# A change to a kernel

A Trainium2 kernel in raw Bass. Each change is traced through the code before it is run; then its result is given, and at the end why.

## The inputs

The reference program's inputs, by name, type and shape:

~~~text
x: float32 [100000, 32]
src: int32 [25000]
dst: int32 [25000]
edge_attr_16: float32 [25000, 16]
edge_weight: float32 [25000]
L0_gnn_kernel: float32 [16, 1024]
L0_gnn_bias: float32 [1024]
L1_gnn_W1: float32 [64, 32]
L1_gnn_b1: float32 [32]
L1_gnn_gamma1: float32 [32]
L1_gnn_beta1: float32 [32]
L1_gnn_W2: float32 [32, 32]
L1_gnn_b2: float32 [32]
L1_gnn_gamma2: float32 [32]
L1_gnn_beta2: float32 [32]
L3_gnn_beta: float32 [1]
L3_gnn_W1: float32 [32, 64]
L3_gnn_b1: float32 [64]
L3_gnn_W2: float32 [64, 32]
L3_gnn_b2: float32 [32]
~~~

## The kernel

This version passes the check below. Parts that the changes do not touch are left out, as marked.

~~~python
import concourse.bass as bass
from concourse import mybir
from contextlib import ExitStack
FP32 = mybir.dt.float32
I32 = mybir.dt.int32
ALU = mybir.AluOpType
ACT = mybir.ActivationFunctionType
AX = mybir.AxisListType
P = 128
D = 32
BOND = 16
H2 = 2 * D
LN_EPS = 1e-05
BN_EPS = 1e-05
MSG_EPS = 1e-07
BIG = 1e38
NOWHERE = 1 << 20
def gnn(nc, x, src, dst, attr, weight, bond_k, bond_b, w1a, b1a, g1a, be1a, w1b, b1b, g1b, be1b,
        beta3, w3a, b3a, w3b, b3b, out):
    NODES = x.shape[0]
    EDGES = src.shape[0]
    TILES = -(-EDGES // (P * 4)) * 4
    SLOTS = P * TILES
    QUADS = TILES // 4
    FULL_P = EDGES // TILES
    REST = EDGES - FULL_P * TILES
    assert FULL_P == P - 1 and 0 < REST < TILES
    SORT_C = 256
    SORT_N = P * SORT_C
    ID_BITS = SORT_N.bit_length() - 1
    HALF = NODES // 2
    LIFT = 1 << (23 - ID_BITS)
    CH = 4
    CT = TILES // CH
    ROW = 20
    LAST_N = -(-NODES // P) * P
    XROWS = 71
    XCH = (NODES // P) // XROWS
    assert XCH * XROWS == NODES // P
    XLEFT = NODES - P * XCH * XROWS
    LOOP = 8
    LOOPS = QUADS // LOOP
    assert LOOPS * LOOP == QUADS - 1
    ctx = ExitStack()
    with ctx:
        def sb(name, shape, dt=FP32):
            return ctx.enter_context(nc.sbuf_tensor(name, shape, dt))
        def pb(name, shape, dt=FP32):
            return ctx.enter_context(nc.psum_tensor(name, shape, dt))
        def sem(name):
            return ctx.enter_context(nc.semaphore(name))
        def dram(name, shape, dt=FP32):
            return nc.dram_tensor(name, shape, dt, kind="Internal").ap()
        sorted_keys = dram("sorted_keys", (SORT_N + 2,))
        edge_rows = dram("edge_rows", (SLOTS, ROW))
        last_slot = dram("last_slot", (LAST_N, 1), I32)
        tables = [dram(f"table{n}", (SLOTS, D)) for n in range(5)]
        x_src = sb("x_src", [P, TILES, D])
        x_dst = sb("x_dst", [P, TILES, D])
        buf_a = sb("buf_a", [P, TILES, D])
        buf_b = sb("buf_b", [P, TILES, D])
        buf_c = sb("buf_c", [P, TILES, D])
        rows = sb("rows", [P, TILES, ROW])
        rows_i = rows[:, :, :].bitcast(I32)
        packed = buf_a[:, :, :].rearrange("p t d -> p (t d)")[:, 0:TILES * ROW].rearrange(
            "p (t r) -> p t r", r=ROW)
        packed_i = packed.bitcast(I32)
        attr_in = buf_b[:, :, 0:BOND]
        key_a = sb("key_a", [P, SORT_C])
        key_b = sb("key_b", [P, SORT_C])
        key_i = sb("key_i", [P, SORT_C], I32)
        key_t = sb("key_t", [P, SORT_C], I32)
# ... lines 73 to 76 left out
        COL_LEVELS = SORT_C.bit_length() - 2
        PART_LEVELS = ID_BITS - COL_LEVELS - 1
        PART_TURNS = P.bit_length() - 1
        sign_col = sb("sign_col", [P, COL_LEVELS, SORT_C])
        sign_part = sb("sign_part", [P, PART_LEVELS])
        zero1 = sb("zero1", [1, 1])
        key_here = sb("key_here", [P, TILES])
        key_prev = sb("key_prev", [P, TILES])
        key_next = sb("key_next", [P, TILES])
        row_index = sb("row_index", [P, TILES], I32)
        src_index = sb("src_index", [P, TILES], I32)
        dst_index = sb("dst_index", [P, TILES], I32)
        tail_index = sb("tail_index", [P, TILES], I32)
        slot_id = sb("slot_id", [P, TILES], I32)
        dst_last = sb("dst_last", [P, TILES], I32)
        weight_s = sb("weight_s", [P, TILES])
        goes_on = sb("goes_on", [P, TILES])
        goes_on_neg = sb("goes_on_neg", [P, TILES])
        not_tail = sb("not_tail", [P, TILES])
# ... lines 96 to 105 left out
        mean = sb("mean", [P, TILES])
        var = sb("var", [P, TILES])
        eps_c = sb("eps_c", [P, 1])
        ident = sb("ident", [P, P])
        ones = sb("ones", [P, P])
# ... lines 111 to 130 left out
        w_t = [sb(f"w_t{n}", [P, 2, P]) for n in range(2)]
        r_t = [sb(f"r_t{n}", [P, 2, P]) for n in range(2)]
        prod = sb("prod", [P, 2, BOND * D])
        x_ring = [sb(f"x_ring{n}", [P, XROWS * D]) for n in range(2)]
        ps_t = [pb(f"ps_t{n}", [P, 4, P]) for n in range(2)]
        ps_u = [pb(f"ps_u{n}", [P, 2, BOND * D]) for n in range(2)]
        ps_o = [pb(f"ps_o{n}", [P, 4, P]) for n in range(2)]
# ... lines 138 to 161 left out
        iotas = sem("iotas")
        ident_made = sem("ident_made")
        keys_blank = sem("keys_blank")
        src_in = sem("src_in")
        edges_blank = sem("edges_blank")
        edges_in = sem("edges_in")
        packed_done = sem("packed_done")
        rows_stored = sem("rows_stored")
        weights_in = sem("weights_in")
        blocks_blank = sem("blocks_blank")
        dve_step = sem("dve_step")
        bond_step = sem("bond_step")
        to_pe = sem("to_pe")
        from_pe = sem("from_pe")
        sorted_done = sem("sorted_done")
        sorted_stored = sem("sorted_stored")
        keys_back = sem("keys_back")
        src_known = sem("src_known")
        last_blank = sem("last_blank")
        last_filled = sem("last_filled")
        x_blank = sem("x_blank")
        got_rows = sem("got_rows")
        dst_known = sem("dst_known")
        got_dst = [sem(f"got_dst{c}") for c in range(CH)]
        got_xs = sem("got_xs")
        last_written = sem("last_written")
        got_last = sem("got_last")
        state_made = sem("state_made")
        state_stored = sem("state_stored")
        centred = sem("centred")
# ... lines 192 to 199 left out
        lin_used = sem("lin_used")
# ... lines 201 to 204 left out
        x_loaded = [sem(f"x_loaded{n}") for n in range(2)]
        x_added = sem("x_added")
        x_stored = [sem(f"x_stored{n}") for n in range(2)]
        out_rows = sem("out_rows")
        final_made = sem("final_made")
        block = ctx.enter_context(nc.Block())
        STEPS = 5
        STATES = 5
        def first_then_second(eng, first, second):
            if eng is None:
                for q in range(QUADS + 1):
                    if q < QUADS:
                        first(q, q % 2)
                    if q and (q % LOOP or q == QUADS):
                        second(q - 1, (q - 1) % 2)
                    elif q:
                        second(q - 1, (q - 1) % 2)
                return
            with eng.Fori(0, LOOPS) as i:
                for j in range(LOOP + 1):
                    if j < LOOP:
                        first(i * LOOP + j, j % 2)
                    if j:
                        second(i * LOOP + j - 1, (j - 1) % 2)
            first(QUADS - 1, (QUADS - 1) % 2)
            second(QUADS - 1, (QUADS - 1) % 2)
        def quad(buf, q):
            return buf[:, bass.ds(q * 4, 4), :].rearrange("p t d -> p (t d)")
        def chunk(buf, c):
            return buf[:, c * CT:(c + 1) * CT]
        def bcast(a, n):
            return a.unsqueeze(len(a.shape)).to_broadcast(list(a.shape) + [n])
        NORMS = [(buf_a, buf_b, var[:, :], D), (buf_a, buf_c, var[:, :], D), (buf_b, buf_c, var[:, :], D),
# ... lines 238 to 240 left out
        def _(sp):
            def by_edge(to, of):
                full = FULL_P * TILES
                yield sp.dma_start(to[0:FULL_P, 0:TILES], of[0:full].rearrange("(p t) k -> p t k", t=TILES))
                yield sp.dma_start(to[FULL_P:P, 0:REST], of[full:EDGES].unsqueeze(0))
            sp.wait_ge(keys_blank, 1)
            for load in by_edge(key_i[:, :].unsqueeze(2), src.unsqueeze(1)):
                load.then_inc(src_in, 16)
            sp.wait_ge(edges_blank, 1)
            for to, of in ((attr_in, attr), (key_prev[:, :].unsqueeze(2), weight.unsqueeze(1)),
                           (dst_index[:, :].unsqueeze(2), dst.unsqueeze(1))):
                for load in by_edge(to, of):
                    load.then_inc(edges_in, 16)
            sp.wait_ge(last_blank, 1)
            sp.dma_start(last_slot[:, 0].rearrange("(p t) -> p t", p=P),
                         buf_c[:, :, :].bitcast(I32).rearrange("p t d -> p (t d)")[:, 0:LAST_N // P])\
                .then_inc(last_filled, 16)
            sp.wait_ge(packed_done, 1)
            sp.dma_start(edge_rows.rearrange("(p t) r -> p t r", p=P), packed).then_inc(rows_stored, 16)
            sp.dma_start(sorted_keys[0:1].unsqueeze(0), zero1[:, :]).then_inc(sorted_stored, 16)
            sp.wait_ge(sorted_done, 1)
            sp.dma_start(sorted_keys[1:1 + SORT_N].rearrange("(p t) -> p t", p=P), key_sorted[:, :])\
                .then_inc(sorted_stored, 16)
            sp.wait_ge(sorted_stored, 32)
            for to, off in ((key_here, 1), (key_prev, 0), (key_next, 2)):
                sp.dma_start(to[:, :], sorted_keys[off:off + SLOTS].rearrange("(p t) -> p t", p=P))\
                    .then_inc(keys_back, 16)
            for n, buf in enumerate((x_src, x_src, buf_c, buf_c, x_src)):
                sp.wait_ge(state_made, n + 1)
                sp.dma_start(tables[n].rearrange("(p t) d -> p t d", p=P), buf[:, :, :])\
                    .then_inc(state_stored, 16)
            sp.wait_ge(state_stored, 16 * STATES)
        @block.scalar
        def _(act):
# ... lines 275 to 277 left out
            def x_rows(t, c):
                return t[0:P * XCH * XROWS, :].rearrange("(p c r) d -> c p (r d)", c=XCH, r=XROWS)[c]
            def load(c):
                if c >= 2:
                    act.wait_ge(x_stored[c % 2], 16 * (c // 2))
                act.dma_start(x_ring[c % 2][:, :], x_rows(x, c)).then_inc(x_loaded[c % 2], 16)
            load(0)
            for c in range(XCH):
                if c + 1 < XCH:
                    load(c + 1)
                act.wait_ge(x_added, c + 1)
                act.dma_start(x_rows(out, c), x_ring[c % 2][:, :]).then_inc(x_stored[c % 2], 16)
            left = x_ring[XCH % 2][0:XLEFT, 0:D]
            act.wait_ge(x_stored[XCH % 2], 16 * (XCH // 2))
            act.dma_start(left, x[P * XCH * XROWS:NODES, :]).then_inc(x_loaded[XCH % 2], 16)
            act.wait_ge(x_added, XCH + 1)
            act.dma_start(out[P * XCH * XROWS:NODES, :], left).then_inc(x_stored[XCH % 2], 16)
            def norm(k):
                of, to, root, count = NORMS[k]
                for c in range(CH):
                    act.wait_ge(centred, k * CH + c + 1)
                    act.activation(chunk(to, c), chunk(of, c), ACT.Square).then_inc(squared, 1)
                act.wait_ge(root_ready, k + 1)
                act.activation(root, root, ACT.Sqrt, bias=eps_c[:, :], scale=1.0 / count).then_inc(rooted, 1)
# ... lines 302 to 313 left out
            def hidden(q, s):
                act.wait_ge(hid_mm, q + 1)
                act.wait_ge(lin_mm, 3 * QUADS + q + 1)
                act.activation(r_t[s][:, :, :], ps_u[s][:, :, 0:P], ACT.Relu, bias=b3a_c[:, :])\
                    .then_inc(hid_done, 1)
            act.sem_inc(copied, 2)
            act.sem_inc(hid_done, 2)
            norm(0)
            first_then_second(act, copy_turned(0, 1), lambda q, s: None)
# ... lines 323 to 334 left out
        def _(gp):
            gp.iota(edge_id[:, 0:TILES], pattern=[[1, TILES]], base=0, channel_multiplier=TILES)\
                .then_inc(iotas, 1)
            gp.iota(edge_id[:, TILES:SORT_C], pattern=[[1, SORT_C - TILES]], base=SLOTS,
                    channel_multiplier=SORT_C - TILES).then_inc(iotas, 1)
            gp.iota(slot_id[:, :], pattern=[[1, TILES]], base=0, channel_multiplier=TILES).then_inc(iotas, 1)
            gp.iota(col_i[:, :], pattern=[[1, SORT_C]], base=0, channel_multiplier=0).then_inc(iotas, 1)
            gp.iota(part_i[:, :], pattern=[[1, 1]], base=0, channel_multiplier=1).then_inc(iotas, 1)
            gp.memset(ident[:, :], 0.0).then_inc(ident_made, 1)
            gp.memset(ones_full[:, :], 1.0).then_inc(ident_made, 1)
            gp.wait_ge(ident_made, 2)
            gp.affine_select(out=ident[:, :], in_=ident[:, :], compare_op=ALU.not_equal, fill=1.0, base=0,
                             pattern=[[-1, P]], channel_multiplier=1).then_inc(ident_made, 1)
            gp.affine_select(out=ones_full[:, :], in_=ones_full[:, :], compare_op=ALU.is_gt, fill=0.0,
                             base=FULL_P, pattern=[[0, P]], channel_multiplier=-1).then_inc(ident_made, 1)
            def gather(to, table, index, t, signal):
                gp.indirect_dma_start(out=to, out_offset=None, in_=table,
                                      in_offset=bass.IndirectOffsetOnAxis(ap=index[:, t:t + 1], axis=0),
                                      bounds_check=min(table.shape[0], NODES) - 1,
                                      oob_is_err=False).then_inc(signal, 16)
            def scatter(table, index, of, t, signal):
                gp.indirect_dma_start(out=table, in_=of, in_offset=None,
                                      out_offset=bass.IndirectOffsetOnAxis(ap=index[:, t:t + 1], axis=0),
                                      bounds_check=NODES - 1, oob_is_err=False).then_inc(signal, 16)
            gp.wait_ge(rows_stored, 16)
            gp.wait_ge(src_known, 1)
            for t in range(TILES):
                gather(rows[:, t, :], edge_rows, row_index, t, got_rows)
            gp.wait_ge(dst_known, 1)
            for t in range(TILES):
                gather(x_dst[:, t, :], x, dst_index, t, got_dst[t // CT])
            gp.wait_ge(x_blank, 1)
            for t in range(TILES):
                gather(x_src[:, t, :], x, src_index, t, got_xs)
            gp.wait_ge(last_filled, 16)
            for t in range(TILES):
                scatter(last_slot, tail_index, slot_id[:, t:t + 1], t, last_written)
            gp.wait_ge(last_written, 16 * TILES)
            for t in range(TILES):
                gather(dst_last[:, t:t + 1], last_slot, dst_index, t, got_last)
            gp.wait_ge(got_last, 16 * TILES)
            for n, buf in enumerate((x_dst, x_dst, buf_b, buf_b, x_dst)):
                gp.wait_ge(state_stored, 16 * (n + 1))
                for t in range(TILES):
                    gather(buf[:, t, :], tables[n], dst_last, t, got_dst[t // CT])
            gp.wait_ge(x_stored[0], 16 * (XCH // 2 + (XCH % 2)  + (1 - XCH % 2)))
            gp.wait_ge(x_stored[1], 16 * (XCH // 2 + XCH % 2))
            gp.wait_ge(final_made, 1)
            for t in range(TILES):
                scatter(out, tail_index, x_src[:, t, :], t, out_rows)
            gp.wait_ge(out_rows, 16 * TILES)
        @block.vector
        def _(v):
            steps = [0]
            def step(ins):
                steps[0] += 1
                ins.then_inc(dve_step, 1)
            def settle():
                v.wait_ge(dve_step, steps[0])
            def link(ins):
                step(ins)
                settle()
            small = [0]
            def pe_does():
                small[0] += 1
                v.sem_inc(to_pe, 1)
                v.wait_ge(from_pe, small[0])
            def over_t(a, n):
                return a.unsqueeze(1).to_broadcast([P, n, D])
            link(v.memset(key_i[:, :], NODES))
            v.sem_inc(keys_blank, 1)
            step(v.memset(attr_in, 0.0))
            step(v.memset(key_prev[:, :], 0.0))
            step(v.memset(dst_index[:, :], 0))
            step(v.memset(packed, 0.0))
            settle()
            v.sem_inc(edges_blank, 1)
            step(v.memset(buf_c[:, :, :].bitcast(I32), NOWHERE))
            step(v.memset(zero1[:, :], 0.0))
            step(v.memset(ones[:, :], 1.0))
            step(v.memset(eps_c[:, :], LN_EPS))
            step(v.memset(x_src[:, :, :], 0.0))
            for t in (bond_bd, w1s_bd, w1d_bd, w2_bd, w3a_bd, w3b_bd):
                step(v.memset(t[:, :], 0.0))
            settle()
            v.sem_inc(last_blank, 1)
            v.sem_inc(x_blank, 1)
            v.sem_inc(blocks_blank, 1)
            v.sem_inc(bond_step, STEPS)
            v.sem_inc(lin_used, 2)
            v.wait_ge(iotas, 5)
            v.wait_ge(src_in, 32)
            link(v.tensor_copy(key_a[:, :], key_i[:, :]))
            link(v.tensor_scalar(key_b[:, :], key_a[:, :], float(HALF), None, ALU.is_ge))
            link(v.tensor_scalar(key_t[:, :], key_a[:, :], float(HALF), None, ALU.is_lt))
            link(v.scalar_tensor_tensor(key_a[:, :], key_b[:, :], -float(HALF), key_a[:, :], ALU.mult, ALU.add))
            link(v.tensor_scalar(key_i[:, :], key_a[:, :], float(LIFT), None, ALU.add))
            link(v.tensor_scalar(key_i[:, :], key_i[:, :], ID_BITS, None, ALU.logical_shift_left))
            link(v.tensor_scalar(key_t[:, :], key_t[:, :], 31, None, ALU.logical_shift_left))
# ... lines 434 to 441 left out
                                     ALU.mult, ALU.add))
            v.wait_ge(edges_in, 16 * 6)
            step(v.tensor_copy(packed[:, :, 0:BOND], attr_in))
            step(v.tensor_copy(packed[:, :, BOND], key_prev[:, :]))
            step(v.tensor_copy(packed_i[:, :, BOND + 1], dst_index[:, :]))
            settle()
            v.sem_inc(packed_done, 1)
            pair = [key_a, key_b]
# ... lines 450 to 462 left out
            def turn_keys():
                pe_does()
                link(v.tensor_copy(pair[1][:, :], ps_key))
                pair.reverse()
# ... lines 467 to 493 left out
            step(v.tensor_scalar(prev, here, half_bit, None, ALU.logical_shift_right))
            step(v.tensor_scalar(nxt, here, (1 << half_bit) - 1, None, ALU.bitwise_and))
            settle()
            link(v.tensor_scalar(src_index[:, :], prev, float(-HALF), float(HALF - LIFT), ALU.mult, ALU.add))
            link(v.tensor_tensor(src_index[:, :], src_index[:, :], nxt, ALU.add))
            v.sem_inc(src_known, 1)
            step(v.scalar_tensor_tensor(tail_index[:, :], not_tail[:, :], float(NOWHERE), src_index[:, :],
                                        ALU.mult, ALU.add))
# ... lines 502 to 513 left out
            link(v.tensor_copy(wide[:, :], from_next[:, 0:1].to_broadcast([P, D])))
            pe_does()
            link(v.tensor_copy(whole_next[:, :], ps_small[0:D, :]))
            v.wait_ge(weights_in, 16 * len(weight_loads))
            link(v.tensor_scalar(rb3a[:, :], b3a_c[0:H2, :], 0.0, None, ALU.max))
            link(v.tensor_copy(rb3a_w[:, :], rb3a[:, :].to_broadcast([H2, P])))
            pe_does()
            link(v.tensor_copy(idle_row[:, :], ps_small[:, 0:D]))
            for c in range(XCH):
                v.wait_ge(x_loaded[c % 2], 16 * (c // 2 + 1))
                ring = x_ring[c % 2][:, :].rearrange("p (r d) -> p r d", d=D)
                link(v.tensor_tensor(ring, ring, over_t(idle_row[:, :], XROWS), ALU.add))
                v.sem_inc(x_added, 1)
            v.wait_ge(x_loaded[XCH % 2], 16 * (XCH // 2 + 1))
            left = x_ring[XCH % 2][0:XLEFT, 0:D]
            link(v.tensor_tensor(left, left, idle_row[0:XLEFT, :], ALU.add))
            v.sem_inc(x_added, 1)
            v.wait_ge(got_rows, 16 * TILES)
            step(v.tensor_copy(dst_index[:, :], rows_i[:, :, BOND + 1]))
            step(v.tensor_copy(weight_s[:, :], rows[:, :, BOND]))
            settle()
            v.sem_inc(dst_known, 1)
            def layer_norm(k, of, passes=None):
                to, sq, _, _ = NORMS[k]
                for c in range(CH):
                    if passes:
                        v.wait_ge(got_dst[c], 16 * CT * passes)
                    part = chunk(mean, c)
                    link(v.tensor_reduce(out=part, in_=chunk(of, c), op=ALU.add, axis=AX.X))
                    link(v.tensor_scalar(part, part, 1.0 / D, None, ALU.mult))
                    link(v.tensor_tensor(chunk(to, c), chunk(of, c), bcast(part, D), ALU.subtract))
                    v.sem_inc(centred, 1)
                for c in range(CH):
                    v.wait_ge(squared, k * CH + c + 1)
                    step(v.tensor_reduce(out=chunk(var, c), in_=chunk(sq, c), op=ALU.add, axis=AX.X))
                settle()
                v.sem_inc(root_ready, 1)
                v.wait_ge(rooted, k + 1)
                link(v.reciprocal(var[:, :], var[:, :]))
                link(v.scalar_tensor_tensor(to[:, :, :], to[:, :, :], 0.0, bcast(var[:, :], D),
                                            ALU.max, ALU.mult))
# ... lines 555 to 595 left out
            def tails_back(to, of):
                link(v.tensor_tensor(to[:, :, :], of[:, :, :], bcast(is_tail[:, :], D), ALU.mult))
                for d in range(D):
                    step(v.tensor_tensor_scan(to[:, ::-1, d], not_tail[:, ::-1], to[:, ::-1, d], 0.0,
                                              op0=ALU.mult, op1=ALU.add))
                step(v.memset(carry_t[:, P:P + 1], 0.0))
                settle()
                pe_does()
                link(v.tensor_tensor_scan(carry_t[:, 0:P][:, ::-1], whole_next[:, ::-1],
                                          ps_small[0:D, ::-1], 0.0, op0=ALU.mult, op1=ALU.add))
                pe_does()
                link(v.tensor_copy(carry[:, :], ps_small[:, 0:D]))
                for d in range(D):
                    step(v.scalar_tensor_tensor(to[:, :, d], from_next[:, :], carry[:, d:d + 1], to[:, :, d],
                                                ALU.mult, ALU.add))
                settle()
            layer_norm(0, x_dst, 1)
            v.wait_ge(last_filled, 16)
            v.sem_inc(input_ready, 1)
            def bond_quad(q, s):
                for h in range(2):
# ... lines 617 to 632 left out
            v.sem_inc(lin_used, QUADS)
            group_prefix(buf_c)
            tails_back(buf_b, buf_c)
            v.wait_ge(got_xs, 16 * TILES)
            link(v.tensor_tensor(x_src[:, :, :], x_src[:, :, :], buf_b[:, :, :], ALU.add))
            v.sem_inc(state_made, 1)
            layer_norm(1, x_src)
# ... lines 640 to 683 left out
            v.wait_ge(state_stored, 16 * STATES)
            def add_quad(q, s):
                v.wait_ge(lin_mm, 3 * QUADS + q + 3)
                v.tensor_tensor(quad(x_src, q), quad(x_src, q), ps_o[s][:, 0, :], ALU.add).then_inc(lin_used, 1)
            first_then_second(v, add_quad, lambda q, s: None)
            v.wait_ge(lin_used, 4 * QUADS + 2)
            v.sem_inc(final_made, 1)
        @block.tensor
        def _(pe):
            small = [0]
            def asked():
                small[0] += 1
                pe.wait_ge(to_pe, small[0])
            def turn_keys(keys):
                asked()
                pe.transpose(ps_t[0][:, 0, :], keys[:, 0:P], ident[:, :])
                pe.transpose(ps_t[0][:, 1, :], keys[:, P:2 * P], ident[:, :]).then_inc(from_pe, 1)
            def turn_wide(a):
                asked()
                pe.transpose(ps_small[0:D, :], a, ident[:, :]).then_inc(from_pe, 1)
            def turn_back(a):
                asked()
                pe.transpose(ps_small[:, 0:D], a, ident[0:D, 0:D]).then_inc(from_pe, 1)
            def group_carry(buf):
                turn_wide(buf[:, TILES - 1, :])
                turn_back(carry_t[:, 0:P])
            def tail_carry(buf):
                turn_wide(buf[:, 0, :])
                turn_back(carry_t[:, 1:P + 1])
# ... lines 713 to 750 left out
            def mlp_products(q, s):
# ... lines 752 to 759 left out
                for u in range(2):
                    last = pe.matmul(ps_o[s][:, 0, H2 * u:H2 * u + H2], r_t[s][:, u, :], w3b_bd[:, :],
                                     start=False, stop=u == 1)
                last.then_inc(lin_mm, 1)
            pe.sem_inc(lin_mm, 2)
            pe.wait_ge(ident_made, 4)
            for n in range(2 * PART_TURNS):
                turn_keys(key_turned[n])
            turn_wide(wide[:, :])
            turn_wide(wide[:, :])
            pe.wait_ge(weights_in, 16 * len(weight_loads))
            asked()
            pe.matmul(ps_small[:, 0:D], rb3a_w[:, :], w3b_bd[0:H2, 0:D], start=True, stop=False)
            pe.matmul(ps_small[:, 0:D], ones[0:1, :], b3b_row[:, 0:D], start=False, stop=True).then_inc(from_pe, 1)
# ... lines 774 to 794 left out
def kernel(**inputs):
# ... lines 796 to 808 left out
    for name in names:
        arrays[f"in_{name}"] = a[name]
        args.append(nc.dram_tensor(f"in_{name}", a[name].shape, mb.dt.from_np(a[name].dtype),
                                   kind="ExternalInput").ap())
    args.append(nc.dram_tensor("out_x", a["x"].shape, mb.dt.float32, kind="ExternalOutput").ap())
    gnn(nc, *args)
    return run(nc, [arrays], core_ids=[0]).results[0]["out_x"]
~~~

## The check

Each version is built for the chip and then run in the instruction-level simulator with its race detector on. The run must end, and the outputs must be finite and agree with the reference within bounds. A version can fail by a data race, a semaphore race, a deadlock, NaN or inf, wrong values, a read of memory that it has not written, or a refusal by the build. The simulator fills memory that was never written with NaN and refuses most reads of bytes that still belong to an earlier tile.

## Change 1, to the kernel above

~~~diff
--- before.py
+++ after.py
@@ -3,6 +3,7 @@
 from contextlib import ExitStack
 FP32 = mybir.dt.float32
 I32 = mybir.dt.int32
+F16 = mybir.dt.float16
 ALU = mybir.AluOpType
 ACT = mybir.ActivationFunctionType
 AX = mybir.AxisListType
@@ -32,12 +33,18 @@
     LIFT = 1 << (23 - ID_BITS)
     CH = 4
     CT = TILES // CH
-    ROW = 20
-    LAST_N = -(-NODES // P) * P
+    W_AT, DST_AT, X_AT = BOND, BOND + 1, BOND + 2
+    ROW = X_AT + D
+    XROW = D + 1
+    LOS = -(-NODES // P)
+    LO_H = LOS // 2
+    LAST_N = LOS * P
     XROWS = 71
     XCH = (NODES // P) // XROWS
     assert XCH * XROWS == NODES // P
     XLEFT = NODES - P * XCH * XROWS
+    HOT = 4
+    HOT_LOOP = 28
     LOOP = 8
     LOOPS = QUADS // LOOP
     assert LOOPS * LOOP == QUADS - 1
@@ -53,19 +60,28 @@
             return nc.dram_tensor(name, shape, dt, kind="Internal").ap()
         sorted_keys = dram("sorted_keys", (SORT_N + 2,))
         edge_rows = dram("edge_rows", (SLOTS, ROW))
-        last_slot = dram("last_slot", (LAST_N, 1), I32)
+        node_last = dram("node_last", (LAST_N,))
+        nodes_x = dram("nodes_x", (NODES, XROW))
         tables = [dram(f"table{n}", (SLOTS, D)) for n in range(5)]
-        x_src = sb("x_src", [P, TILES, D])
-        x_dst = sb("x_dst", [P, TILES, D])
-        buf_a = sb("buf_a", [P, TILES, D])
-        buf_b = sb("buf_b", [P, TILES, D])
+        rows = sb("rows", [P, TILES, ROW])
+        x_src = rows[:, :, X_AT:ROW]
+        x_dst_rows = sb("x_dst_rows", [P, TILES, XROW])
+        x_dst = x_dst_rows[:, :, 0:D]
+        buf_ab = sb("buf_ab", [P, 2, TILES, D])
+        buf_a = buf_ab[:, 0]
+        buf_b = buf_ab[:, 1]
         buf_c = sb("buf_c", [P, TILES, D])
-        rows = sb("rows", [P, TILES, ROW])
-        rows_i = rows[:, :, :].bitcast(I32)
-        packed = buf_a[:, :, :].rearrange("p t d -> p (t d)")[:, 0:TILES * ROW].rearrange(
+        packed = buf_ab[:, :, :, :].rearrange("p a t d -> p (a t d)")[:, 0:TILES * ROW].rearrange(
             "p (t r) -> p t r", r=ROW)
-        packed_i = packed.bitcast(I32)
-        attr_in = buf_b[:, :, 0:BOND]
+        early = buf_c[:, :, :].rearrange("p t d -> p (t d)")
+        PAD = XROWS * XROW
+        x_pad = [early[:, n * PAD:(n + 1) * PAD].rearrange("p (r k) -> p r k", k=XROW) for n in range(2)]
+        early2 = x_dst_rows[:, :, :].rearrange("p t k -> p (t k)")
+        cnt, tot, run, turned_last = (early2[:, n * 896:n * 896 + w] for n, w in
+                                      enumerate((LOS, LOS, LOS, 7 * P)))
+        ones_wide = early2[:, 4 * 896:4 * 896 + LOS]
+        attr_in = rows[:, :, :].rearrange("p t r -> p (t r)")[:, 0:TILES * BOND].rearrange(
+            "p (t k) -> p t k", k=BOND)
         key_a = sb("key_a", [P, SORT_C])
         key_b = sb("key_b", [P, SORT_C])
         key_i = sb("key_i", [P, SORT_C], I32)
@@ -77,7 +93,7 @@
         COL_LEVELS = SORT_C.bit_length() - 2
         PART_LEVELS = ID_BITS - COL_LEVELS - 1
         PART_TURNS = P.bit_length() - 1
-        sign_col = sb("sign_col", [P, COL_LEVELS, SORT_C])
+        sign_col = sb("sign_col", [P, COL_LEVELS, SORT_C], F16)
         sign_part = sb("sign_part", [P, PART_LEVELS])
         zero1 = sb("zero1", [1, 1])
         key_here = sb("key_here", [P, TILES])
@@ -87,8 +103,16 @@
         src_index = sb("src_index", [P, TILES], I32)
         dst_index = sb("dst_index", [P, TILES], I32)
         tail_index = sb("tail_index", [P, TILES], I32)
-        slot_id = sb("slot_id", [P, TILES], I32)
         dst_last = sb("dst_last", [P, TILES], I32)
+        src_raw = dst_last
+        last_sb = sb("last_sb", [P, NODES // P])
+        last_left = sb("last_left", [XLEFT, 1])
+        src_hi = sb("src_hi", [P, TILES])
+        src_lo = sb("src_lo", [P, TILES])
+        lo_iota = sb("lo_iota", [P, LOS], F16)
+        hot_lo = [sb(f"hot_lo{n}", [P, LOS], F16) for n in range(HOT)]
+        hot_hi = [sb(f"hot_hi{n}", [P, P], F16) for n in range(HOT)]
+        upper = sb("upper", [P, P])
         weight_s = sb("weight_s", [P, TILES])
         goes_on = sb("goes_on", [P, TILES])
         goes_on_neg = sb("goes_on_neg", [P, TILES])
@@ -131,7 +155,8 @@
         w_t = [sb(f"w_t{n}", [P, 2, P]) for n in range(2)]
         r_t = [sb(f"r_t{n}", [P, 2, P]) for n in range(2)]
         prod = sb("prod", [P, 2, BOND * D])
-        x_ring = [sb(f"x_ring{n}", [P, XROWS * D]) for n in range(2)]
+        x_ring = [sb("x_ring0", [P, XROWS * D]),
+                  buf_ab[:, :, :, :].rearrange("p a t d -> p (a t d)")[:, TILES * ROW:TILES * ROW + XROWS * D]]
         ps_t = [pb(f"ps_t{n}", [P, 4, P]) for n in range(2)]
         ps_u = [pb(f"ps_u{n}", [P, 2, BOND * D]) for n in range(2)]
         ps_o = [pb(f"ps_o{n}", [P, 4, P]) for n in range(2)]
@@ -177,15 +202,19 @@
         sorted_stored = sem("sorted_stored")
         keys_back = sem("keys_back")
         src_known = sem("src_known")
-        last_blank = sem("last_blank")
-        last_filled = sem("last_filled")
-        x_blank = sem("x_blank")
+        hot_made = sem("hot_made")
+        hot_used = sem("hot_used")
+        counted = sem("counted")
+        last_made = sem("last_made")
+        last_stored = sem("last_stored")
+        last_back = sem("last_back")
+        x_padded = sem("x_padded")
+        padded_stored = [sem(f"padded_stored{n}") for n in range(2)]
         got_rows = sem("got_rows")
         dst_known = sem("dst_known")
+        last_known = sem("last_known")
         got_dst = [sem(f"got_dst{c}") for c in range(CH)]
         got_xs = sem("got_xs")
-        last_written = sem("last_written")
-        got_last = sem("got_last")
         state_made = sem("state_made")
         state_stored = sem("state_stored")
         centred = sem("centred")
@@ -215,9 +244,7 @@
                 for q in range(QUADS + 1):
                     if q < QUADS:
                         first(q, q % 2)
-                    if q and (q % LOOP or q == QUADS):
-                        second(q - 1, (q - 1) % 2)
-                    elif q:
+                    if q:
                         second(q - 1, (q - 1) % 2)
                 return
             with eng.Fori(0, LOOPS) as i:
@@ -244,27 +271,37 @@
                 yield sp.dma_start(to[0:FULL_P, 0:TILES], of[0:full].rearrange("(p t) k -> p t k", t=TILES))
                 yield sp.dma_start(to[FULL_P:P, 0:REST], of[full:EDGES].unsqueeze(0))
             sp.wait_ge(keys_blank, 1)
-            for load in by_edge(key_i[:, :].unsqueeze(2), src.unsqueeze(1)):
-                load.then_inc(src_in, 16)
+            for to in (src_raw, key_i):
+                for load in by_edge(to[:, :].unsqueeze(2), src.unsqueeze(1)):
+                    load.then_inc(src_in, 16)
             sp.wait_ge(edges_blank, 1)
             for to, of in ((attr_in, attr), (key_prev[:, :].unsqueeze(2), weight.unsqueeze(1)),
                            (dst_index[:, :].unsqueeze(2), dst.unsqueeze(1))):
                 for load in by_edge(to, of):
                     load.then_inc(edges_in, 16)
-            sp.wait_ge(last_blank, 1)
-            sp.dma_start(last_slot[:, 0].rearrange("(p t) -> p t", p=P),
-                         buf_c[:, :, :].bitcast(I32).rearrange("p t d -> p (t d)")[:, 0:LAST_N // P])\
-                .then_inc(last_filled, 16)
-            sp.wait_ge(packed_done, 1)
-            sp.dma_start(edge_rows.rearrange("(p t) r -> p t r", p=P), packed).then_inc(rows_stored, 16)
+            sp.wait_ge(sorted_done, 1)
             sp.dma_start(sorted_keys[0:1].unsqueeze(0), zero1[:, :]).then_inc(sorted_stored, 16)
-            sp.wait_ge(sorted_done, 1)
             sp.dma_start(sorted_keys[1:1 + SORT_N].rearrange("(p t) -> p t", p=P), key_sorted[:, :])\
                 .then_inc(sorted_stored, 16)
             sp.wait_ge(sorted_stored, 32)
             for to, off in ((key_here, 1), (key_prev, 0), (key_next, 2)):
                 sp.dma_start(to[:, :], sorted_keys[off:off + SLOTS].rearrange("(p t) -> p t", p=P))\
                     .then_inc(keys_back, 16)
+            sp.wait_ge(last_made, 1)
+            by_lo = node_last.rearrange("(l h) -> l h", h=P)
+            whole_blocks = LOS // P
+            tl = turned_last.rearrange("p (b h) -> p b h", h=P)
+            sp.dma_start(by_lo[0:whole_blocks * P].rearrange("(b l) h -> l b h", l=P), tl[:, 0:whole_blocks])\
+                .then_inc(last_stored, 16)
+            sp.dma_start(by_lo[whole_blocks * P:LOS], tl[0:LOS - whole_blocks * P, whole_blocks])\
+                .then_inc(last_stored, 16)
+            sp.wait_ge(last_stored, 32)
+            full = P * XCH * XROWS
+            sp.dma_start(last_sb[:, :], node_last[0:full].rearrange("(p r) -> p r", p=P)).then_inc(last_back, 16)
+            sp.dma_start(last_left[:, :], node_last[full:NODES].unsqueeze(1)).then_inc(last_back, 16)
+            sp.wait_ge(packed_done, 1)
+            sp.wait_ge(got_xs, 16 * TILES)
+            sp.dma_start(edge_rows.rearrange("(p t) r -> p t r", p=P), packed).then_inc(rows_stored, 16)
             for n, buf in enumerate((x_src, x_src, buf_c, buf_c, x_src)):
                 sp.wait_ge(state_made, n + 1)
                 sp.dma_start(tables[n].rearrange("(p t) d -> p t d", p=P), buf[:, :, :])\
@@ -281,17 +318,32 @@
                 if c >= 2:
                     act.wait_ge(x_stored[c % 2], 16 * (c // 2))
                 act.dma_start(x_ring[c % 2][:, :], x_rows(x, c)).then_inc(x_loaded[c % 2], 16)
+            def pad(c, ring, tail, padded, to):
+                act.wait_ge(x_loaded[c % 2], 16 * (c // 2 + 1))
+                if c >= 2:
+                    act.wait_ge(padded_stored[c % 2], 16 * (c // 2))
+                act.activation(padded[:, :, D], tail, ACT.Copy).then_inc(x_padded, 1)
+                act.activation(padded[:, :, 0:D], ring, ACT.Copy).then_inc(x_padded, 1)
+                act.wait_ge(x_padded, 2 * c + 2)
+                act.dma_start(to, padded).then_inc(padded_stored[c % 2], 16)
+            full = P * XCH * XROWS
+            padded_rows = nodes_x[0:full].rearrange("(p c r) k -> c p r k", c=XCH, r=XROWS)
+            left = x_ring[XCH % 2][0:XLEFT, 0:D]
             load(0)
+            act.wait_ge(last_back, 32)
             for c in range(XCH):
                 if c + 1 < XCH:
                     load(c + 1)
+                pad(c, x_ring[c % 2][:, :].rearrange("p (r d) -> p r d", d=D),
+                    last_sb[:, c * XROWS:(c + 1) * XROWS], x_pad[c % 2], padded_rows[c])
                 act.wait_ge(x_added, c + 1)
                 act.dma_start(x_rows(out, c), x_ring[c % 2][:, :]).then_inc(x_stored[c % 2], 16)
-            left = x_ring[XCH % 2][0:XLEFT, 0:D]
             act.wait_ge(x_stored[XCH % 2], 16 * (XCH // 2))
-            act.dma_start(left, x[P * XCH * XROWS:NODES, :]).then_inc(x_loaded[XCH % 2], 16)
+            act.dma_start(left, x[full:NODES, :]).then_inc(x_loaded[XCH % 2], 16)
+            pad(XCH, left.unsqueeze(1), last_left[:, :], x_pad[XCH % 2][0:XLEFT, 0:1],
+                nodes_x[full:NODES].unsqueeze(1))
             act.wait_ge(x_added, XCH + 1)
-            act.dma_start(out[P * XCH * XROWS:NODES, :], left).then_inc(x_stored[XCH % 2], 16)
+            act.dma_start(out[full:NODES, :], left).then_inc(x_stored[XCH % 2], 16)
             def norm(k):
                 of, to, root, count = NORMS[k]
                 for c in range(CH):
@@ -316,6 +368,8 @@
                 act.wait_ge(lin_mm, 3 * QUADS + q + 1)
                 act.activation(r_t[s][:, :, :], ps_u[s][:, :, 0:P], ACT.Relu, bias=b3a_c[:, :])\
                     .then_inc(hid_done, 1)
+            for n in range(2):
+                act.wait_ge(x_stored[n], 16 * ((XCH + 2 - n) // 2))
             act.sem_inc(copied, 2)
             act.sem_inc(hid_done, 2)
             norm(0)
@@ -337,12 +391,16 @@
                 .then_inc(iotas, 1)
             gp.iota(edge_id[:, TILES:SORT_C], pattern=[[1, SORT_C - TILES]], base=SLOTS,
                     channel_multiplier=SORT_C - TILES).then_inc(iotas, 1)
-            gp.iota(slot_id[:, :], pattern=[[1, TILES]], base=0, channel_multiplier=TILES).then_inc(iotas, 1)
+            gp.iota(lo_iota[:, :], pattern=[[1, LOS]], base=0, channel_multiplier=0,
+                    allow_small_or_imprecise_dtypes=True).then_inc(iotas, 1)
             gp.iota(col_i[:, :], pattern=[[1, SORT_C]], base=0, channel_multiplier=0).then_inc(iotas, 1)
             gp.iota(part_i[:, :], pattern=[[1, 1]], base=0, channel_multiplier=1).then_inc(iotas, 1)
             gp.memset(ident[:, :], 0.0).then_inc(ident_made, 1)
             gp.memset(ones_full[:, :], 1.0).then_inc(ident_made, 1)
-            gp.wait_ge(ident_made, 2)
+            gp.memset(upper[:, :], 1.0).then_inc(ident_made, 1)
+            gp.wait_ge(ident_made, 3)
+            gp.affine_select(out=upper[:, :], in_=upper[:, :], compare_op=ALU.is_ge, fill=0.0, base=0,
+                             pattern=[[1, P]], channel_multiplier=-1).then_inc(ident_made, 1)
             gp.affine_select(out=ident[:, :], in_=ident[:, :], compare_op=ALU.not_equal, fill=1.0, base=0,
                              pattern=[[-1, P]], channel_multiplier=1).then_inc(ident_made, 1)
             gp.affine_select(out=ones_full[:, :], in_=ones_full[:, :], compare_op=ALU.is_gt, fill=0.0,
@@ -350,38 +408,35 @@
             def gather(to, table, index, t, signal):
                 gp.indirect_dma_start(out=to, out_offset=None, in_=table,
                                       in_offset=bass.IndirectOffsetOnAxis(ap=index[:, t:t + 1], axis=0),
-                                      bounds_check=min(table.shape[0], NODES) - 1,
+                                      bounds_check=table.shape[0] - 1,
                                       oob_is_err=False).then_inc(signal, 16)
             def scatter(table, index, of, t, signal):
                 gp.indirect_dma_start(out=table, in_=of, in_offset=None,
                                       out_offset=bass.IndirectOffsetOnAxis(ap=index[:, t:t + 1], axis=0),
                                       bounds_check=NODES - 1, oob_is_err=False).then_inc(signal, 16)
+            gp.wait_ge(edges_blank, 1)
+            gp.wait_ge(src_in, 16 * 4)
+            for t in range(TILES):
+                gather(packed[:, t, X_AT:ROW], x, src_raw, t, got_xs)
             gp.wait_ge(rows_stored, 16)
             gp.wait_ge(src_known, 1)
             for t in range(TILES):
                 gather(rows[:, t, :], edge_rows, row_index, t, got_rows)
             gp.wait_ge(dst_known, 1)
+            for n in range(2):
+                gp.wait_ge(padded_stored[n], 16 * ((XCH + 2 - n) // 2))
             for t in range(TILES):
-                gather(x_dst[:, t, :], x, dst_index, t, got_dst[t // CT])
-            gp.wait_ge(x_blank, 1)
-            for t in range(TILES):
-                gather(x_src[:, t, :], x, src_index, t, got_xs)
-            gp.wait_ge(last_filled, 16)
-            for t in range(TILES):
-                scatter(last_slot, tail_index, slot_id[:, t:t + 1], t, last_written)
-            gp.wait_ge(last_written, 16 * TILES)
-            for t in range(TILES):
-                gather(dst_last[:, t:t + 1], last_slot, dst_index, t, got_last)
-            gp.wait_ge(got_last, 16 * TILES)
+                gather(x_dst_rows[:, t, :], nodes_x, dst_index, t, got_dst[t // CT])
+            gp.wait_ge(last_known, 1)
             for n, buf in enumerate((x_dst, x_dst, buf_b, buf_b, x_dst)):
                 gp.wait_ge(state_stored, 16 * (n + 1))
                 for t in range(TILES):
                     gather(buf[:, t, :], tables[n], dst_last, t, got_dst[t // CT])
-            gp.wait_ge(x_stored[0], 16 * (XCH // 2 + (XCH % 2)  + (1 - XCH % 2)))
-            gp.wait_ge(x_stored[1], 16 * (XCH // 2 + XCH % 2))
+            for n in range(2):
+                gp.wait_ge(x_stored[n], 16 * ((XCH + 2 - n) // 2))
             gp.wait_ge(final_made, 1)
             for t in range(TILES):
-                scatter(out, tail_index, x_src[:, t, :], t, out_rows)
+                scatter(out, tail_index, buf_c[:, t, :], t, out_rows)
             gp.wait_ge(out_rows, 16 * TILES)
         @block.vector
         def _(v):
@@ -401,7 +456,9 @@
                 v.wait_ge(from_pe, small[0])
             def over_t(a, n):
                 return a.unsqueeze(1).to_broadcast([P, n, D])
-            link(v.memset(key_i[:, :], NODES))
+            step(v.memset(key_i[:, :], NODES))
+            step(v.memset(src_raw[:, :], NODES))
+            settle()
             v.sem_inc(keys_blank, 1)
             step(v.memset(attr_in, 0.0))
             step(v.memset(key_prev[:, :], 0.0))
@@ -409,25 +466,28 @@
             step(v.memset(packed, 0.0))
             settle()
             v.sem_inc(edges_blank, 1)
-            step(v.memset(buf_c[:, :, :].bitcast(I32), NOWHERE))
             step(v.memset(zero1[:, :], 0.0))
             step(v.memset(ones[:, :], 1.0))
             step(v.memset(eps_c[:, :], LN_EPS))
-            step(v.memset(x_src[:, :, :], 0.0))
+            step(v.memset(ones_wide, 1.0))
             for t in (bond_bd, w1s_bd, w1d_bd, w2_bd, w3a_bd, w3b_bd):
                 step(v.memset(t[:, :], 0.0))
             settle()
-            v.sem_inc(last_blank, 1)
-            v.sem_inc(x_blank, 1)
             v.sem_inc(blocks_blank, 1)
             v.sem_inc(bond_step, STEPS)
             v.sem_inc(lin_used, 2)
             v.wait_ge(iotas, 5)
-            v.wait_ge(src_in, 32)
+            v.wait_ge(src_in, 16 * 4)
             link(v.tensor_copy(key_a[:, :], key_i[:, :]))
-            link(v.tensor_scalar(key_b[:, :], key_a[:, :], float(HALF), None, ALU.is_ge))
-            link(v.tensor_scalar(key_t[:, :], key_a[:, :], float(HALF), None, ALU.is_lt))
-            link(v.scalar_tensor_tensor(key_a[:, :], key_b[:, :], -float(HALF), key_a[:, :], ALU.mult, ALU.add))
+            step(v.tensor_scalar(key_b[:, :], key_a[:, :], -1.0, float(HALF - 1), ALU.mult, ALU.add))
+            step(v.tensor_scalar(key_t[:, :], key_a[:, :], float(HALF), None, ALU.is_lt))
+            step(v.tensor_scalar(tail_index[:, :], key_i[:, 0:TILES], P - 1, None, ALU.bitwise_and))
+            step(v.tensor_scalar(row_index[:, :], key_i[:, 0:TILES], P.bit_length() - 1, None,
+                                 ALU.logical_shift_right))
+            settle()
+            step(v.tensor_copy(src_hi[:, :], tail_index[:, :]))
+            step(v.tensor_copy(src_lo[:, :], row_index[:, :]))
+            link(v.scalar_tensor_tensor(key_a[:, :], key_a[:, :], -float(HALF), key_b[:, :], ALU.add, ALU.max))
             link(v.tensor_scalar(key_i[:, :], key_a[:, :], float(LIFT), None, ALU.add))
             link(v.tensor_scalar(key_i[:, :], key_i[:, :], ID_BITS, None, ALU.logical_shift_left))
             link(v.tensor_scalar(key_t[:, :], key_t[:, :], 31, None, ALU.logical_shift_left))
@@ -442,8 +502,8 @@
                                      ALU.mult, ALU.add))
             v.wait_ge(edges_in, 16 * 6)
             step(v.tensor_copy(packed[:, :, 0:BOND], attr_in))
-            step(v.tensor_copy(packed[:, :, BOND], key_prev[:, :]))
-            step(v.tensor_copy(packed_i[:, :, BOND + 1], dst_index[:, :]))
+            step(v.tensor_copy(packed[:, :, W_AT], key_prev[:, :]))
+            step(v.tensor_copy(packed[:, :, DST_AT], dst_index[:, :]))
             settle()
             v.sem_inc(packed_done, 1)
             pair = [key_a, key_b]
@@ -494,8 +554,10 @@
             step(v.tensor_scalar(prev, here, half_bit, None, ALU.logical_shift_right))
             step(v.tensor_scalar(nxt, here, (1 << half_bit) - 1, None, ALU.bitwise_and))
             settle()
-            link(v.tensor_scalar(src_index[:, :], prev, float(-HALF), float(HALF - LIFT), ALU.mult, ALU.add))
-            link(v.tensor_tensor(src_index[:, :], src_index[:, :], nxt, ALU.add))
+            link(v.tensor_scalar(mean[:, :], prev, -2.0, 1.0, ALU.mult, ALU.add))
+            link(v.scalar_tensor_tensor(mean[:, :], nxt, -float(LIFT), mean[:, :], ALU.add, ALU.mult))
+            link(v.scalar_tensor_tensor(mean[:, :], prev, -1.0, mean[:, :], ALU.mult, ALU.add))
+            link(v.tensor_scalar(src_index[:, :], mean[:, :], float(HALF), None, ALU.add))
             v.sem_inc(src_known, 1)
             step(v.scalar_tensor_tensor(tail_index[:, :], not_tail[:, :], float(NOWHERE), src_index[:, :],
                                         ALU.mult, ALU.add))
@@ -514,23 +576,56 @@
             link(v.tensor_copy(wide[:, :], from_next[:, 0:1].to_broadcast([P, D])))
             pe_does()
             link(v.tensor_copy(whole_next[:, :], ps_small[0:D, :]))
+            def hot(t, s):
+                v.wait_ge(hot_used, t + 1)
+                v.tensor_scalar(hot_lo[s][:, :], lo_iota[:, :], src_lo[:, bass.ds(t, 1)], None, ALU.is_equal)\
+                    .then_inc(hot_made, 1)
+                v.tensor_scalar(hot_hi[s][:, :], lo_iota[:, 0:P], src_hi[:, bass.ds(t, 1)], None, ALU.is_equal)\
+                    .then_inc(hot_made, 1)
+            with v.Fori(0, TILES // HOT_LOOP) as i:
+                for j in range(HOT_LOOP):
+                    hot(i * HOT_LOOP + j, j % HOT)
+            v.wait_ge(counted, 1)
+            for h in range(2):
+                step(v.tensor_copy(cnt[:, h * LO_H:(h + 1) * LO_H], ps_o[h][:, :, :].rearrange(
+                    "p a b -> p (a b)")[:, 0:LO_H]))
+            settle()
+            pe_does()
+            for h in range(2):
+                part = slice(h * LO_H, (h + 1) * LO_H)
+                step(v.tensor_copy(tot[:, part], ps_u[1][:, h, 0:LO_H]))
+            settle()
+            link(v.tensor_tensor_scan(run, ones_wide, tot, -1.0, op0=ALU.mult, op1=ALU.add))
+            link(v.tensor_tensor(run, run, tot, ALU.subtract))
+            for h in range(2):
+                part = slice(h * LO_H, (h + 1) * LO_H)
+                step(v.tensor_tensor(run[:, part], run[:, part], ps_u[0][:, h, 0:LO_H], ALU.add))
+            step(v.tensor_scalar(cnt, cnt, 0.0, float(NOWHERE), ALU.is_equal, ALU.mult))
+            settle()
+            link(v.tensor_tensor(run, run, cnt, ALU.add))
+            pe_does()
+            for b in range(-(-LOS // P)):
+                w = min(P, LOS - b * P)
+                step(v.tensor_copy(turned_last[0:w, b * P:(b + 1) * P], ps_t[b // 4][0:w, b % 4, :]))
+            settle()
+            v.sem_inc(last_made, 1)
             v.wait_ge(weights_in, 16 * len(weight_loads))
             link(v.tensor_scalar(rb3a[:, :], b3a_c[0:H2, :], 0.0, None, ALU.max))
             link(v.tensor_copy(rb3a_w[:, :], rb3a[:, :].to_broadcast([H2, P])))
             pe_does()
             link(v.tensor_copy(idle_row[:, :], ps_small[:, 0:D]))
             for c in range(XCH):
-                v.wait_ge(x_loaded[c % 2], 16 * (c // 2 + 1))
+                v.wait_ge(x_padded, 2 * c + 2)
                 ring = x_ring[c % 2][:, :].rearrange("p (r d) -> p r d", d=D)
                 link(v.tensor_tensor(ring, ring, over_t(idle_row[:, :], XROWS), ALU.add))
                 v.sem_inc(x_added, 1)
-            v.wait_ge(x_loaded[XCH % 2], 16 * (XCH // 2 + 1))
+            v.wait_ge(x_padded, 2 * XCH + 2)
             left = x_ring[XCH % 2][0:XLEFT, 0:D]
             link(v.tensor_tensor(left, left, idle_row[0:XLEFT, :], ALU.add))
             v.sem_inc(x_added, 1)
             v.wait_ge(got_rows, 16 * TILES)
-            step(v.tensor_copy(dst_index[:, :], rows_i[:, :, BOND + 1]))
-            step(v.tensor_copy(weight_s[:, :], rows[:, :, BOND]))
+            step(v.tensor_copy(dst_index[:, :], rows[:, :, DST_AT]))
+            step(v.tensor_copy(weight_s[:, :], rows[:, :, W_AT]))
             settle()
             v.sem_inc(dst_known, 1)
             def layer_norm(k, of, passes=None):
@@ -610,7 +705,8 @@
                                                 ALU.mult, ALU.add))
                 settle()
             layer_norm(0, x_dst, 1)
-            v.wait_ge(last_filled, 16)
+            link(v.tensor_copy(dst_last[:, :], x_dst_rows[:, :, D]))
+            v.sem_inc(last_known, 1)
             v.sem_inc(input_ready, 1)
             def bond_quad(q, s):
                 for h in range(2):
@@ -633,7 +729,6 @@
             v.sem_inc(lin_used, QUADS)
             group_prefix(buf_c)
             tails_back(buf_b, buf_c)
-            v.wait_ge(got_xs, 16 * TILES)
             link(v.tensor_tensor(x_src[:, :, :], x_src[:, :, :], buf_b[:, :, :], ALU.add))
             v.sem_inc(state_made, 1)
             layer_norm(1, x_src)
@@ -684,7 +779,9 @@
             v.wait_ge(state_stored, 16 * STATES)
             def add_quad(q, s):
                 v.wait_ge(lin_mm, 3 * QUADS + q + 3)
-                v.tensor_tensor(quad(x_src, q), quad(x_src, q), ps_o[s][:, 0, :], ALU.add).then_inc(lin_used, 1)
+                v.tensor_tensor(buf_c[:, bass.ds(q * 4, 4), :], x_src[:, bass.ds(q * 4, 4), :],
+                                ps_o[s][:, 0, :].rearrange("p (t d) -> p t d", d=D), ALU.add)\
+                    .then_inc(lin_used, 1)
             first_then_second(v, add_quad, lambda q, s: None)
             v.wait_ge(lin_used, 4 * QUADS + 2)
             v.sem_inc(final_made, 1)
@@ -762,11 +859,38 @@
                                      start=False, stop=u == 1)
                 last.then_inc(lin_mm, 1)
             pe.sem_inc(lin_mm, 2)
-            pe.wait_ge(ident_made, 4)
+            pe.sem_inc(hot_used, HOT)
+            pe.wait_ge(ident_made, 6)
             for n in range(2 * PART_TURNS):
                 turn_keys(key_turned[n])
             turn_wide(wide[:, :])
             turn_wide(wide[:, :])
+            def count(t, s, start=False, stop=False):
+                pe.wait_ge(hot_made, 2 * t + 2)
+                for h in range(2):
+                    last = pe.matmul(ps_o[h][:, :, :].rearrange("p a b -> p (a b)")[:, 0:LO_H], hot_hi[s][:, :],
+                                     hot_lo[s][:, h * LO_H:(h + 1) * LO_H], start=start, stop=stop)
+                last.then_inc(hot_used, 1)
+            for j in range(HOT_LOOP):
+                count(j, j % HOT, start=j == 0)
+            with pe.Fori(1, TILES // HOT_LOOP - 1) as i:
+                for j in range(HOT_LOOP):
+                    count(i * HOT_LOOP + j, j % HOT)
+            for j in range(HOT_LOOP):
+                count(TILES - HOT_LOOP + j, j % HOT, stop=j == HOT_LOOP - 1)
+            pe.wait_ge(hot_used, TILES + HOT)
+            pe.sem_inc(counted, 1)
+            asked()
+            for h in range(2):
+                part = cnt[:, h * LO_H:(h + 1) * LO_H]
+                pe.matmul(ps_u[0][:, h, 0:LO_H], upper[:, :], part, start=True, stop=True)
+                last = pe.matmul(ps_u[1][:, h, 0:LO_H], ones[:, :], part, start=True, stop=True)
+            last.then_inc(from_pe, 1)
+            asked()
+            for b in range(-(-LOS // P)):
+                w = min(P, LOS - b * P)
+                last = pe.transpose(ps_t[b // 4][0:w, b % 4, :], run[:, b * P:b * P + w], ident[:, :])
+            last.then_inc(from_pe, 1)
             pe.wait_ge(weights_in, 16 * len(weight_loads))
             asked()
             pe.matmul(ps_small[:, 0:D], rb3a_w[:, :], w3b_bd[0:H2, 0:D], start=True, stop=False)
~~~

### Trace

1. Hunks in order.
   - Constants: ROW becomes BOND+2+D = 50, XROW 33. LOS, LO_H, HOT=4 and HOT_LOOP=28 are new.
   - Buffers: `last_slot` gives way to `node_last` and `nodes_x`. `x_src` becomes a view of `rows`, `x_dst` a view of `x_dst_rows`. `buf_a` and `buf_b` are halves of `buf_ab`. `x_pad` lies in `buf_c`; `cnt`, `tot`, `run`, `turned_last`, `ones_wide` lie in `x_dst_rows`; `attr_in` lies in `rows`.
   - `sign_col` is F16, `slot_id` goes, the hot buffers arrive, `x_ring[1]` moves into `buf_ab`.
   - Semaphores: last_blank, last_filled, x_blank, last_written and got_last go; hot_made to last_known arrive.
   - SP, ACT, Pool, DVE and PE get the matching work: x is gathered early, per-node counts replace the scatter, x is padded with its last slot, and the final sum goes to `buf_c`.

2. Sizes. HOT_LOOP must divide TILES and QUADS must be 8k+1. XROWS=71 with XCH 11 gives 781 blocks, consistent with about 100000 nodes, and TILES 196 fits (QUADS 49). With these, LOS=782, LO_H=391, XLEFT=32, SLOTS=25088, ID_BITS=15, LIFT=256.
   - Packed takes 196*50=9800 floats, then ring 1 takes 2272, ending at 12072 of 12544.
   - `x_pad` takes 2*2343=4686 of 6272. `ones_wide` ends at 3584+782=4366 of 6468.
   - Large buffers were 141120 bytes and are 140336. Additions are about 14080 (last_sb 3124, hot_lo 6256, and so on); savings in sign_col, x_ring and slot_id are 3584+9088+784. The total shrinks slightly.

3. Does the new key still sort? `key_b` = HALF-1-key, then (key-HALF) max key_b. For key 0 the magnitude is 49999 with sign set; for 49999 it is 0; for 50000 it is 0 positive; the pad 100000 gives 50000. Plus 256 is 50256, below 65536, with exponent field at most 196, so no inf and no denormal. Ascending float order is now ascending src. Pads must already have come last, because only the first SLOTS keys are reloaded.
   - Decode with sign 1: -(HALF-1-key)-1+HALF = key. With sign 0: key-HALF+HALF = key. `half_bit` is set in unseen lines.
   - Scratch: `tail_index` and `row_index` are written before `settle()` and copied to `src_hi`, `src_lo` before the next link ends, so `key_i` is not overwritten under a reader.

4. Do the hot rings hold? PE adds 4 to `hot_used`. DVE tile t waits t+1: t=0 needs 1, t=4 needs 5, which is one count done. PE waits 2t+2 on `hot_made`, both increments coming in DVE order.
   - PE peels j=0..27, loops i=1..5, then runs 168..195. Tile 100 uses slot 0 on both sides, since 28 is a multiple of 4. At the end 196+4=200 meets `TILES + HOT`, then `counted`.
   - `start` is true at tile 0 only, for h=0 and h=1 in separate banks `ps_o[0]` and `ps_o[1]`, 391 columns each. The Trainium skill's PSUM page has one such start clear its whole bank; nothing else printed writes these banks until the group ends.
   - fp16 represents 0..781 exactly and 0/1 products accumulate in fp32 PSUM. The `is_equal` scalar is a [P,1] fp32 operand, which is legal.

5. Is the prefix right? `upper` keeps j-p>=0, so its product is the inclusive count over hi for each lo. The scan from -1 minus `tot` is the exclusive total minus 1. Their sum is the index of the node's last edge in ascending order. Pads land at lo 781, hi 32, beyond NODES. Zero counts add 2^20, which the table bound of 25087 skips.
   - `ps_u` has one bank per h; each DVE add takes one PSUM input. `cnt` is overwritten only after `pe_does()`.
   - Turns: b=0..6, last w=14, into `ps_t[0]` and `ps_t[1]`. `ps_small`, wherever it aliases, was copied to `whole_next` with a link before DVE made the first hot pair.
   - The DMAs write lo rows 0..767 and 768..781, so `node_last` is fully written before its reload at `last_stored` 32.

6. Padding on ACT. Row p*781+c*71+r matches `last_sb[:, c*XROWS...]`. For c=0, x_loaded needs 16; x_padded reaches 2, and DVE waits 2 before adding in place, so the raw x is copied first. For c=2, padded_stored[0] needs 16. For c=11, padded_stored[1] needs 80 from c=1,3,5,7,9, x_loaded[1] needs 96 from six loads, x_padded 24. The remainder's shapes agree: [32,1,32] and [32,1]. Each count is reachable.

7. Could the new order deadlock? SP waits `sorted_done`, then `last_made`; DVE's printed path to `last_made` needs key reloads, `counted` and PE turns, all issued earlier. Pool gathers x after `edges_blank` and src_in 64 (four loads), ahead of `rows_stored`. ACT's `last_back` wait follows `last_made`. DVE's `x_padded` wait comes after it. No cycle appears. Every wait on a removed semaphore is gone from SP, Pool and DVE in the printed lines.

8. Overlays: who still reads old bytes?
   - `x_dst_rows` is gathered after `padded_stored` 96 and 96, which follows `last_back`, `last_stored` and the turned copies.
   - `rows` over `attr_in`: gathers follow `rows_stored`, which follows `packed_done`.
   - `buf_a` is written by layer_norm 0 after got_dst, later than the `edge_rows` store. `buf_b` holds ring 1; ACT's added x_stored waits (6 stores each, 96) precede Square into `buf_b`.
   - `buf_c` holds `x_pad`; stores finish before the x_dst gathers that DVE awaits.
   - `dst_last` over `src_raw`: got_xs precedes rows_stored, and DVE writes it after got_rows and got_dst.
   The skipped pad lanes of packed keep zero from `step(v.memset(packed, 0.0))`, so nothing unwritten is read.

9. `ident_made`: three memsets and three selects give 6, which PE awaits; Pool awaits 3. Any other waiter would be unseen. `sp` stores `zero1` after `sorted_done`, later than its memset.

10. Final sum: `buf_c` is written after state_stored 80; `x_src` keeps its 50-float stride and the PSUM operand is split to (t d), giving matching [P,4,32] shapes. Pool scatters after `final_made`, which follows lin_used 4*QUADS+2. Whether a last-pass PE read of `buf_c` remains is in left-out lines (pair_products, second_products, NORMS tail), as is any `quad` of the strided `x_src`. The fp16 `sign_col` holds signs used in flip, left out too; plus or minus 1 is exact in fp16.

11. Weighing. No fault is found in the printed lines. The riskiest new access is the gather into `x_dst_rows` over `turned_last` and `run`; `gp.wait_ge(padded_stored[n], ...)` closes it. Remaining risk lies in unseen users of the changed views and in `sign_col`'s dtype. The forecast is a pass.

Verdict before the run: it passes the check (chance of passing: 80 in 100).

### Result

The version passed the check.

## Why change 1 passed

A near version failed with a data race:

~~~text
RaceCondition: Single-core race (core 0)
READ(zero1) without proper synchronization with prior op WRITE(zero1) which is DVE instruction #7, but this READ is only synchronized with DVE instructions through #6. The current op is SDMA packets on HWDGE queue of SP (qSPDynamicHW) engines 0 (#10 on engine 0).
Prior Instruction I-6120 : DVE Memset out=[dt.float32@zero1_set:[[1, 1], [1, 1]]] mode=Const constant=0  update:S[dve_step]++1
[cut]
~~~

From that version to this one:

~~~diff
--- before.py
+++ after.py
@@ -280,6 +280,6 @@
                 for load in by_edge(to, of):
                     load.then_inc(edges_in, 16)
+            sp.wait_ge(sorted_done, 1)
             sp.dma_start(sorted_keys[0:1].unsqueeze(0), zero1[:, :]).then_inc(sorted_stored, 16)
-            sp.wait_ge(sorted_done, 1)
             sp.dma_start(sorted_keys[1:1 + SORT_N].rearrange("(p t) -> p t", p=P), key_sorted[:, :])\
                 .then_inc(sorted_stored, 16)
~~~

The easiest place to break was the `zero1` store on SP. In the passing kernel, `sp.wait_ge(last_blank, 1)` stood ahead of it. DVE raised that semaphore only after `settle()` had covered `step(v.memset(zero1[:, :], 0.0))`. `sp.wait_ge(packed_done, 1)` stood ahead of the store too, and DVE raises that semaphore later still. The change removes `last_blank` together with the fill of `last_slot` and moves the `packed_done` wait below the store, so the store needed another wait. This version places `sp.wait_ge(sorted_done, 1)` before the store of `zero1` instead of after it.

The near version kept the old place of that wait. There the last DVE signal that SP had taken was `edges_blank`. By then DVE had issued six memsets: `key_i`, `src_raw`, `attr_in`, `key_prev`, `dst_index` and `packed`. The memset of `zero1` is the seventh. That matches "prior op WRITE(zero1) which is DVE instruction #7", synchronized "only ... through #6". The message names both accesses, and the one moved line is the whole difference between the versions.

The rule comes from the message and the code: a DMA's read must follow a wait or an explicit drain that covers the write of its source. The DVE line that raises `sorted_done` is left out. That it follows the memset is shown by the clean run.

On a chip. No chip run of this version is shown, and a pass in the simulator leaves that open.

The trace in hindsight. The forecast was right. Step 9 decided the point with "`sp` stores `zero1` after `sorted_done`, later than its memset". It rests on a left-out increment of `sorted_done`, and it does not say that `last_blank` and `packed_done` had protected this store before. Step 7 counted the removed waits as gone without listing what else each had ordered, and step 11 ranked the `x_dst_rows` gather as the riskiest new access. The sizes in step 2 rest on the node and edge counts that the inputs give. The run settles for the checker the doubts left open in step 10 about late readers of `buf_c` and about the fp16 `sign_col`.

To carry over. When a change deletes a semaphore along with the transfer it served, or moves a wait further down its queue, list every later read on the waiting queue that the wait also ordered, and find for each the new wait that covers its writer.
